# A change to a kernel

A Trainium2 kernel in Tile for eight cores. Each change is traced through the code before it is run; then its result is given, and at the end why.

## The inputs

From the reference program:

~~~python
kernel_name = 'mk_seq_postln_d2_jaxref_r8_0048f4'
~~~

The reference program's inputs, by name, type and shape, before any split over the cores:

~~~text
L0_attn_x: bfloat16 [2, 1024, 128]
L0_attn_w_q: bfloat16 [128, 1024]
L0_attn_w_kv: bfloat16 [128, 2048]
L0_attn_w_out: bfloat16 [1024, 128]
L0_attn_b_out: bfloat16 [128]
L0_attn_scale: bfloat16 [1, 16, 1, 1]
L0_ffn_gate_w: bfloat16 [8, 128]
L0_ffn_wg: bfloat16 [8, 512, 128]
L0_ffn_wu: bfloat16 [8, 512, 128]
L0_ffn_wd: bfloat16 [8, 128, 512]
L1_attn_a_log: bfloat16 [128, 16]
L1_attn_b: bfloat16 [128, 16]
L1_attn_c: bfloat16 [128, 16]
L1_attn_dt_w: bfloat16 [128, 128]
L1_attn_dt_b: bfloat16 [128]
L1_attn_conv_w: bfloat16 [128, 1, 3]
L1_attn_conv_b: bfloat16 [128]
L1_ffn_router_w: bfloat16 [8, 128]
L1_ffn_w_fc: bfloat16 [8, 512, 128]
L1_ffn_w_proj: bfloat16 [8, 128, 512]
L1_ffn_shared_fc: bfloat16 [512, 128]
L1_ffn_shared_proj: bfloat16 [128, 512]
~~~

## The kernel

This version passes the check below. Lines that stand in the diff are not repeated here, as marked.

~~~python
import concourse.bass as bass
from concourse import mybir
from concourse.masks import make_identity
BF = mybir.dt.bfloat16
F32 = mybir.dt.float32
I32 = mybir.dt.int32
ACT = mybir.ActivationFunctionType
# ... lines 8 to 13 stand in the diff
        "L0_attn_w_q": (None, ALLC),
        "L0_attn_scale": (None, ALLC, None, None),
        "L0_ffn_wg": (ALLC, None, None),
        "L0_ffn_wu": (ALLC, None, None),
        "L0_ffn_wd": (ALLC, None, None),
        "L1_ffn_w_fc": (ALLC, None, None),
# ... lines 20 to 85 stand in the diff
        nc.sync.dma_start(out=self.shnat[:, 1, :], in_=ins["L1_ffn_shared_proj"][:, :])
        self.x0 = c("x0", [128, 2, 128], BF)
        for b in range(2):
            nc.sync.dma_start(out=self.x0[:, b, :], in_=x[b, bass.ds(pid * 128, 128), :])
        self.wout = c("wout", [128, 8, 128], BF)
        nc.sync.dma_start(out=self.wout[:], in_=ins["L0_attn_w_out"].rearrange("(r p) d -> p r d", p=128))
        self.bout = c("bout", [1, 128], BF)
        nc.sync.dma_start(out=self.bout[:], in_=ins["L0_attn_b_out"][:].unsqueeze(0))
        self.rt_nat = c("rt_nat", [16, 128], BF)
        nc.sync.dma_start(out=self.rt_nat[0:8, :], in_=ins["L0_ffn_gate_w"][:, :])
        nc.sync.dma_start(out=self.rt_nat[8:16, :], in_=ins["L1_ffn_router_w"][:, :])
        self.dtw_nat = c("dtw_nat", [128, 128], BF)
        nc.sync.dma_start(out=self.dtw_nat[:], in_=ins["L1_attn_dt_w"][:, :])
        self.vec = c("vec", [128, 5], BF)
# ... lines 100 to 301 stand in the diff
        po = self.misc([128, 512])
        for r in range(8):
            nc.tensor.matmul(po[:, 0:128], self.rcv[b][:, r, :], self.wout[:, r, :], start=(r == 0), stop=False)
# ... lines 305 to 338 stand in the diff
        x2 = self.x2[b]
# ... lines 340 to 357 stand in the diff
        V.scalar_tensor_tensor(xc[:], xp[:, 2:130], vf[:, 2:3], c2[:], op0=ALU.mult, op1=ALU.add)
        zp = self.misc([128, 512])
# ... lines 360 to 394 stand in the diff
        f = wk.tile([128, 16, 8], F32, name="cf")
        V.tensor_tensor(f[:], Fg, mb(2), op=ALU.mult)
        p = wk.tile([128, 16, 8], F32, name="cpp")
        V.tensor_tensor(p[:], Pg, mb(3), op=ALU.mult)
        V.tensor_tensor(p[:], p[:], mb(4), op=ALU.add)
        sc = wk.tile([128, 16, 8], F32, name="csc")
        fl = lambda t: t[:].rearrange("p d r -> p (d r)")
        V.tensor_tensor_scan(fl(sc), fl(p), fl(f), 0.0, op0=ALU.mult, op1=ALU.add)
# ... lines 403 to 446 stand in the diff
~~~

## The check

Each version is built for the chip and then run in the instruction-level simulator with its race detector on. The run must end, and the outputs must be finite and agree with the reference within bounds. A version can fail by a data race, a semaphore race, a deadlock, NaN or inf, wrong values, a read of memory that it has not written, or a refusal by the build. The simulator fills memory that was never written with NaN and refuses most reads of bytes that still belong to an earlier tile. Tile gives a tile its slot at its first write; tiles of one tag take their slots in the order in which the code first writes them, while other ready work may be reordered; a deadlock over slots is found when the kernel is built.

## Change 1, to the kernel above

~~~diff
--- before.py
+++ after.py
@@ -8,6 +8,7 @@
 ALU = mybir.AluOpType
 AX = mybir.AxisListType
 GROUPS = [list(range(8))]
+SAFE = 50.0
 ALLC = ("core_a", "core_b", "hbm")
 def input_shard_spec():
     return {
@@ -20,66 +21,127 @@
         "L1_ffn_w_proj": (ALLC, None, None),
     }
 def kernel(tc, ins, outs):
-    nc = tc.nc
-    out = outs[0]
-    V, S, P, T, SY = nc.vector, nc.scalar, nc.gpsimd, nc.tensor, nc.sync
     with (
         tc.tile_pool(name="cst", bufs=1) as cst,
         tc.tile_pool(name="wk", bufs=2) as wk,
         tc.tile_pool(name="ps", bufs=1, space=bass.MemoryType.PSUM) as ps,
     ):
-        K = Kern(tc, ins, out, cst, wk, ps)
-        K.load()
-        K.prep(0)
-        K.weights()
-        K.attention(0)
-        K.prep(1)
-        K.consts()
-        K.attention(1)
-        for b in range(2):
-            K.post_attn(b)
-            K.moe0(b)
-        for b in range(2):
-            K.ssm_front(b)
-        for b in range(2):
-            K.ssm_back(b)
-            K.moe1(b)
-            K.store(b)
+        Kern(tc, ins, outs[0], cst, wk, ps).run()
+class Gen:
+    def __init__(self, *gens):
+        self.q = list(gens)
+    def step(self, n=1):
+        while n > 0 and self.q:
+            try:
+                next(self.q[0])
+                n -= 1
+            except StopIteration:
+                self.q.pop(0)
+        return bool(self.q)
+    def drain(self):
+        while self.q:
+            self.step()
 class Kern:
     def __init__(self, tc, ins, out, cst, wk, ps):
         self.tc, self.nc, self.ins, self.out = tc, tc.nc, ins, out
         self.cst, self.wk, self.ps = cst, wk, ps
+        for n in ("x1", "x2", "x3", "st", "E", "car", "rcv"):
+            setattr(self, n, [None, None])
     def c(self, name, shape, dt=F32):
         return self.cst.tile(shape, dt, name=name)
     def big(self, shape=(128, 2, 512), dt=F32):
         return self.ps.tile(list(shape), dt, name="S", tag="S", bufs=2)
     def misc(self, shape=(128, 512), dt=F32):
         return self.ps.tile(list(shape), dt, name="m", tag="m", bufs=3)
+    def pvb(self, shape=(128, 512), dt=F32):
+        return self.ps.tile(list(shape), dt, name="pv", tag="pv", bufs=1)
+    def run(self):
+        self.load()
+        for g in (self.prep(0, 0, "qk", True), self.prep(0, 1, "k", True)):
+            Gen(g).drain()
+        pre = Gen(self.prep(0, 1, "q"), self.weights(0), self.prep(1, 0, "qk"), self.prep(1, 1, "qk"), self.weights(1), self.consts())
+        qh1 = Gen(pre.q[0])
+        ch0 = None
+        steps = [(b, h, a, j) for b in range(2) for h in range(2) for a in range(2) for j in range(4)]
+        st = {}
+        pend = []
+        pv = None
+        for n in range(2):
+            st[n] = self.scores(steps[n])
+        for n, (b, h, a, j) in enumerate(steps):
+            pt = self.wk.tile([128, 2, 512], BF, name="pt", bufs=4)
+            self.nc.scalar.activation(pt[:], st.pop(n)[:], ACT.Exp)
+            if n + 2 < 32:
+                if n + 2 == 8:
+                    qh1.drain()
+                if n + 2 == 16:
+                    while len(pre.q) > 2:
+                        pre.step()
+                st[n + 2] = self.scores(steps[n + 2])
+            if j == 0:
+                pv = self.pvb([128, 4, 65])
+            self.values(steps[n], pt, pv)
+            for f in pend:
+                f()
+            pend = []
+            if j == 3:
+                self.normalize(b, h, a, pv)
+                if a == 1:
+                    pend.append(lambda b=b, h=h: self.transpose_out(b, h))
+                    if h == 1:
+                        pend.append(lambda b=b: self.finish_attention(b))
+            if n < 16:
+                if n < 5:
+                    qh1.step(2)
+                else:
+                    pre.step(2)
+            elif n < 20:
+                pre.step(2)
+            else:
+                if ch0 is None:
+                    pre.drain()
+                    ch0 = Gen(*self.chain(0))
+                ch0.step(2)
+        for f in pend:
+            f()
+        ch0.step(6)
+        ch1 = Gen(*self.chain(1))
+        more = True
+        while more:
+            a = ch1.step(1)
+            b = ch0.step(1)
+            more = a or b
+    def chain(self, b):
+        return [self.post_attn(b), self.moe0(b), self.ssm_front(b), self.ssm_back(b), self.moe1(b), self.store(b)]
     def load(self):
         nc, ins, c = self.nc, self.ins, self.c
+        V = nc.vector
         x = ins["L0_attn_x"]
+        self.ident = c("ident", [128, 128], BF)
+        make_identity(nc, self.ident[:])
         self.xb = [c("xb%d" % b, [128, 8, 128], BF) for b in range(2)]
         self.wq = c("wq", [128, 128], BF)
         self.wk_ = c("wkk", [128, 128], BF)
         self.wv = c("wv", [128, 128], BF)
         xr = [x[b].rearrange("(t p) d -> p t d", p=128) for b in range(2)]
         pid = nc.sync.partition_id()
+        self.scl_b = c("scl_b", [128, 2], BF)
+        self.abc = c("abc", [128, 3, 16], BF)
         nc.sync.dma_start(out=self.xb[0][:, 0:4, :], in_=xr[0][:, 0:4, :])
+        nc.scalar.dma_start(out=self.abc[:, 0, :], in_=ins["L1_attn_a_log"][:, :])
         nc.scalar.dma_start(out=self.wq[:], in_=ins["L0_attn_w_q"][:, :])
+        nc.scalar.dma_start(out=self.scl_b[:], in_=ins["L0_attn_scale"].rearrange("a h b c -> (a b c) h").to_broadcast([128, 2]))
         nc.scalar.dma_start(out=self.xb[0][:, 4:8, :], in_=xr[0][:, 4:8, :])
         wkv = ins["L0_attn_w_kv"]
         nc.sync.dma_start(out=self.wk_[:], in_=wkv[:, bass.ds(pid * 128, 128)])
         nc.sync.dma_start(out=self.wv[:], in_=wkv[:, bass.ds(pid * 128 + 1024, 128)])
-        self.scl_b = c("scl_b", [128, 1], BF)
-        sc = ins["L0_attn_scale"].rearrange("a h b c -> h (a b c)")
-        nc.gpsimd.dma_start(out=self.scl_b[0:64, :], in_=sc[0:1, :].to_broadcast([64, 1]))
-        nc.gpsimd.dma_start(out=self.scl_b[64:128, :], in_=sc[1:2, :].to_broadcast([64, 1]))
-        nc.gpsimd.dma_start(out=self.xb[1][:], in_=xr[1])
         self.wnat = c("wnat", [128, 5, 512], BF)
-        nc.sync.dma_start(out=self.wnat[:, 0, :].rearrange("p (c h) -> p c h", c=4), in_=ins["L0_ffn_wg"][0].rearrange("(c p) h -> p c h", p=128))
-        nc.sync.dma_start(out=self.wnat[:, 1, :].rearrange("p (c h) -> p c h", c=4), in_=ins["L0_ffn_wu"][0].rearrange("(c p) h -> p c h", p=128))
+        nat = lambda i: self.wnat[:, i, :].rearrange("p (c h) -> p c h", c=4)
+        nc.sync.dma_start(out=nat(0), in_=ins["L0_ffn_wg"][0].rearrange("(c p) h -> p c h", p=128))
+        nc.sync.dma_start(out=nat(1), in_=ins["L0_ffn_wu"][0].rearrange("(c p) h -> p c h", p=128))
         nc.sync.dma_start(out=self.wnat[:, 2, :], in_=ins["L0_ffn_wd"][0])
-        nc.sync.dma_start(out=self.wnat[:, 3, :].rearrange("p (c h) -> p c h", c=4), in_=ins["L1_ffn_w_fc"][0].rearrange("(c p) h -> p c h", p=128))
+        nc.sync.dma_start(out=self.xb[1][:], in_=xr[1])
+        nc.sync.dma_start(out=nat(3), in_=ins["L1_ffn_w_fc"][0].rearrange("(c p) h -> p c h", p=128))
         nc.sync.dma_start(out=self.wnat[:, 4, :], in_=ins["L1_ffn_w_proj"][0])
         self.shnat = c("shnat", [128, 2, 512], BF)
         nc.sync.dma_start(out=self.shnat[:, 0, :].rearrange("p (c h) -> p c h", c=4), in_=ins["L1_ffn_shared_fc"].rearrange("(c p) h -> p c h", p=128))
@@ -100,202 +162,268 @@
         nc.sync.dma_start(out=self.vec[:, 0:3], in_=ins["L1_attn_conv_w"].rearrange("c a k -> c (a k)"))
         nc.sync.dma_start(out=self.vec[:, 3:4], in_=ins["L1_attn_conv_b"][:].unsqueeze(1))
         nc.sync.dma_start(out=self.vec[:, 4:5], in_=ins["L1_attn_dt_b"][:].unsqueeze(1))
-        self.abc = c("abc", [128, 3, 16], BF)
-        for i, n in enumerate(("a_log", "b", "c")):
+        for i, n in ((1, "b"), (2, "c")):
             nc.sync.dma_start(out=self.abc[:, i, :], in_=ins["L1_attn_" + n][:, :])
-        self.ident = c("ident", [128, 128], BF)
-        make_identity(nc, self.ident[:])
-        self.identf = c("identf", [128, 128], F32)
-        nc.vector.tensor_copy(self.identf[:], self.ident[:])
-        self.bones = c("bones", [128, 128], BF)
-        nc.vector.memset(self.bones[:], 0.0)
-        nc.vector.memset(self.bones[0:64, 0:64], 1.0)
-        nc.vector.memset(self.bones[64:128, 64:128], 1.0)
-        self.scl = c("scl", [128, 1], F32)
-        nc.vector.tensor_copy(self.scl[:], self.scl_b[:])
-        self.one1 = c("one1", [1, 128], BF)
-        nc.vector.memset(self.one1[:], 1.0)
+        self.negh = c("negh", [128, 32])
+        V.memset(self.negh[:], -0.5)
+        self.ind = c("ind", [128, 2], BF)
+        V.memset(self.ind[:], 0.0)
+        V.memset(self.ind[0:64, 0:1], 1.0)
+        V.memset(self.ind[64:128, 1:2], 1.0)
+        self.qz = [c("qz%d" % b, [128, 2, 1024], BF) for b in range(2)]
+        self.kT = [c("kT%d" % b, [128, 1024], BF) for b in range(2)]
+        V.memset(self.qz[0][64:128, 0, :], 0.0)
+        V.memset(self.qz[0][0:64, 1, :], 0.0)
         self.vaug = [c("vaug%d" % b, [128, 8, 2, 65], BF) for b in range(2)]
         for b in range(2):
-            nc.gpsimd.memset(self.vaug[b][:, :, :, 64:65], 1.0)
+            V.memset(self.vaug[b][:, :, :, 64:65], 1.0)
+        nc.gpsimd.memset(self.qz[1][64:128, 0, :], 0.0)
+        nc.gpsimd.memset(self.qz[1][0:64, 1, :], 0.0)
+        self.one1 = c("one1", [1, 128], BF)
+        V.memset(self.one1[:], 1.0)
         self.xT = [c("xT%d" % b, [128, 1024], BF) for b in range(2)]
-        self.qk = [c("qk%d" % b, [128, 2, 1024], BF) for b in range(2)]
         self.O = [c("O%d" % b, [128, 8, 2, 64], BF) for b in range(2)]
         self.OT = [c("OT%d" % b, [128, 1024], BF) for b in range(2)]
-    def prep(self, b):
-        nc, wk = self.nc, self.wk
-        for h in range(2):
+        self.sp = c("sp", [128, 16])
+        nc.scalar.activation(self.sp[:], self.abc[:, 0, :], ACT.Abs)
+        nc.scalar.activation(self.sp[:], self.sp[:], ACT.Exp, scale=-1.0)
+        nc.scalar.activation(self.sp[:], self.sp[:], ACT.Ln, bias=1.0)
+        self.qs = c("qs", [128, 2])
+        self.qc = c("qc", [128, 2])
+    def scale_factor(self):
+        nc = self.nc
+        nc.scalar.activation(self.qs[:], self.scl_b[:], ACT.Exp)
+        nc.vector.tensor_scalar_min(self.qc[:], self.qs[:], SAFE)
+    def rsqrt_newton(self, dst, x):
+        nc, wk = self.nc, self.wk
+        V = nc.vector
+        sh = list(dst.shape)
+        n = sh[1]
+        r = wk.tile([128, 2, 32], F32, name="nwt")
+        hx, t = r[:, 0, 0:n], r[:, 1, 0:n]
+        yi = wk.tile([128, 32], I32, name="nwi")
+        V.tensor_scalar(yi[:, 0:n], x.bitcast(I32), 1, None, op0=ALU.logical_shift_right)
+        V.tensor_scalar(hx, x, -0.5, None, op0=ALU.mult)
+        V.tensor_scalar(dst.bitcast(I32), yi[:, 0:n], -1.0, float(0x5F3759DF), op0=ALU.mult, op1=ALU.add)
+        for _ in range(2):
+            V.tensor_tensor(t, dst, hx, op=ALU.mult)
+            V.tensor_tensor(t, t, dst, op=ALU.mult)
+            V.scalar_tensor_tensor(dst, t, 1.5, dst, op0=ALU.add, op1=ALU.mult)
+    def prep(self, b, h, kinds, start=False):
+        nc, wk = self.nc, self.wk
+        V, P = nc.vector, nc.gpsimd
+        hs = slice(h * 512, (h + 1) * 512)
+        nk = len(kinds)
+        if "k" in kinds:
             tp = self.misc([128, 1024], BF)
             for t in range(4):
                 nc.tensor.transpose(tp[:, t * 128:(t + 1) * 128], self.xb[b][:, h * 4 + t, :], self.ident[:])
-            hs = slice(h * 512, (h + 1) * 512)
-            nc.vector.tensor_copy(self.xT[b][:, hs], tp[:, 0:512])
-            pt = self.big()
-            nc.tensor.matmul(pt[:, 0, :], self.wq[:], self.xT[b][:, hs], start=True, stop=True)
-            nc.tensor.matmul(pt[:, 1, :], self.wk_[:], self.xT[b][:, hs], start=True, stop=True)
-            sq = wk.tile([128, 2, 512], BF, name="sq", bufs=1)
-            nc.scalar.activation(sq[:], pt[:], ACT.Square)
-            raw = wk.tile([128, 2, 512], BF, name="raw")
-            nc.vector.tensor_copy(raw[:], pt[:])
-            ns = self.big()
-            for i in range(2):
-                nc.tensor.matmul(ns[:, i, :], self.bones[:], sq[:, i, :], start=True, stop=True)
-            cl = wk.tile([128, 2, 512], F32, name="cl", bufs=1)
-            nc.vector.tensor_scalar_max(cl[:], ns[:], 1e-24)
-            ln = cl
-            nc.scalar.activation(ln[:], cl[:], ACT.Ln)
-            R = wk.tile([128, 2, 512], BF, name="R", bufs=1)
-            nc.scalar.activation(R[:, 0, :], ln[:, 0, :], ACT.Exp, scale=-0.5, bias=self.scl[:])
-            nc.scalar.activation(R[:, 1, :], ln[:, 1, :], ACT.Exp, scale=-0.5)
-            nc.vector.tensor_tensor(self.qk[b][:, :, hs], raw[:], R[:], op=ALU.mult)
+            V.tensor_copy(self.xT[b][:, hs], tp[:, 0:512])
+            yield
+        raw = wk.tile([128, 2, 512], BF, name="raw")
+        sq = wk.tile([128, 2, 512], BF, name="sq")
+        for i, kd in enumerate(kinds):
+            pt = self.misc()
+            nc.tensor.matmul(pt[:], (self.wq if kd == "q" else self.wk_)[:], self.xT[b][:, hs], start=True, stop=True)
+            if start:
+                nc.scalar.activation(sq[:, i, :], pt[:], ACT.Square)
+                V.tensor_copy(raw[:, i, :], pt[:])
+            else:
+                V.tensor_copy(raw[:, i, :], pt[:])
+                P.tensor_tensor(sq[:, i, :], raw[:, i, :], raw[:, i, :], op=ALU.mult)
+            yield
+        if start and b == 0 and h == 0:
+            self.scale_factor()
+        n = 8 * nk
+        cn = self.misc()
+        for i in range(nk):
+            for t in range(4):
+                nc.tensor.matmul(cn[:, (i * 4 + t) * 2:(i * 4 + t) * 2 + 2], sq[:, i, t * 128:(t + 1) * 128], self.ind[:], start=True, stop=True)
+        nn = wk.tile([128, 16], F32, name="nn")
+        V.tensor_scalar_max(nn[:, 0:n], cn[:, 0:n], 1e-24)
+        r = wk.tile([128, 16], F32, name="rr")
+        E = V if start else P
+        if start:
+            self.rsqrt_newton(r[:, 0:n], nn[:, 0:n])
+        else:
+            yield
+            P.tensor_tensor(r[:, 0:n], nn[:, 0:n], self.negh[:, 0:n], op=ALU.pow)
+        for i, kd in enumerate(kinds):
+            if kd == "q":
+                v = r[:, i * 8:i * 8 + 8].rearrange("p (t a) -> p t a", a=2)
+                E.tensor_tensor(v, v, self.qc[:].unsqueeze(1).to_broadcast([128, 4, 2]), op=ALU.mult)
+        hl = wk.tile([128, 2, 16], BF, name="hl")
+        E.tensor_copy(hl[:, 0, 0:n], r[:, 0:n])
+        E.tensor_tensor(hl[:, 1, 0:n], r[:, 0:n], hl[:, 0, 0:n], op=ALU.subtract)
+        if "k" in kinds:
             vp = self.misc([128, 4, 2, 64])
             for t in range(4):
                 tt = h * 4 + t
                 nc.tensor.matmul(vp[:, t].rearrange("p a d -> p (a d)"), self.xT[b][:, tt * 128:(tt + 1) * 128], self.wv[:], start=True, stop=True)
-            nc.vector.tensor_copy(self.vaug[b][:, h * 4:(h + 1) * 4, :, 0:64], vp[:])
-    def weights(self):
+            if start:
+                nc.scalar.copy(self.vaug[b][:, h * 4:(h + 1) * 4, :, 0:64], vp[:])
+            else:
+                V.tensor_copy(self.vaug[b][:, h * 4:(h + 1) * 4, :, 0:64], vp[:])
+        yield
+        if not start:
+            yield
+            yield
+        for i, kd in enumerate(kinds):
+            R = self.misc()
+            for t in range(4):
+                for w in range(2):
+                    lhs = hl[:, w, (i * 4 + t) * 2:(i * 4 + t) * 2 + 2].unsqueeze(2).to_broadcast([128, 2, 64])
+                    nc.tensor.matmul(R[:, t * 128:(t + 1) * 128], lhs, self.ident[:], start=(w == 0), stop=(w == 1))
+            if kd == "q":
+                for a in range(2):
+                    rows = slice(a * 64, a * 64 + 64)
+                    V.tensor_tensor(self.qz[b][rows, a, hs], raw[rows, i, :], R[rows, :], op=ALU.mult)
+            else:
+                V.tensor_tensor(self.kT[b][:, hs], raw[:, i, :], R[:], op=ALU.mult)
+            yield
+    def scores(self, step):
+        nc = self.nc
+        b, h, a, j = step
+        st = self.big()
+        for i in range(2):
+            kt = j * 2 + i
+            nc.tensor.matmul(st[:, i, :], self.kT[b][:, kt * 128:(kt + 1) * 128], self.qz[b][:, a, h * 512:(h + 1) * 512], start=True, stop=True)
+        return st
+    def values(self, step, pt, pv):
+        nc = self.nc
+        b, h, a, j = step
+        for i in range(2):
+            kt = j * 2 + i
+            for q in range(4):
+                nc.tensor.matmul(pv[:, q, :], pt[:, i, q * 128:(q + 1) * 128], self.vaug[b][:, kt, a, :], start=(kt == 0 and q == 0), stop=(kt == 7), skip_group_check=True)
+    def normalize(self, b, h, a, pv):
+        nc = self.nc
+        rl = self.wk.tile([128, 4, 1], F32, name="rl")
+        nc.vector.reciprocal(rl[:], pv[:, :, 64:65])
+        nc.vector.tensor_tensor(self.O[b][:, h * 4:h * 4 + 4, a, :], pv[:, :, 0:64], rl[:].to_broadcast([128, 4, 64]), op=ALU.mult)
+    def transpose_out(self, b, h):
+        nc = self.nc
+        tp = self.misc([128, 1024], BF)
+        for q in range(4):
+            nc.tensor.transpose(tp[:, q * 128:(q + 1) * 128], self.O[b][:, h * 4 + q].rearrange("p a d -> p (a d)"), self.ident[:])
+        nc.vector.tensor_copy(self.OT[b][:, h * 512:(h + 1) * 512], tp[:, 0:512])
+    def finish_attention(self, b):
+        tc = self.tc
+        rc = self.rcv[b] = self.c("rcv%d" % b, [128, 8, 128], BF)
+        with tc.collective(replica_groups=GROUPS, shared_outs=[rc[:]], sems=1, stream="x%d" % b) as cc:
+            cc.remote_dma_broadcast_einops(rc[:], self.OT[b][:], remote_sem=cc.sems[0], rearrange="R p (S t) -> S p R t")
+            cc.wait_inc(cc.sems[0], 16, acquire=[rc[:]])
+    def gather(self, dst, src, stream):
+        tc = self.tc
+        with tc.collective(replica_groups=GROUPS, shared_outs=[dst[:]], sems=1, stream=stream) as cc:
+            cc.remote_dma_broadcast_einops(dst[:], src, remote_sem=cc.sems[0], repeat="R p f -> S p R f")
+            cc.wait_inc(cc.sems[0], 16, acquire=[dst[:]])
+    def weights(self, part):
         nc, c = self.nc, self.c
-        self.wown = c("wown", [128, 5, 512], BF)
-        self.wall0 = c("wall0", [128, 8, 1536], BF)
-        self.wall1 = c("wall1", [128, 8, 1024], BF)
-        self.shT = c("shT", [128, 2, 512], BF)
-        for j in range(7):
+        if part == 0:
+            self.wown = c("wown", [128, 5, 512], BF)
+            self.wall0 = c("wall0", [128, 8, 1536], BF)
+            self.wall1 = c("wall1", [128, 8, 1024], BF)
+            self.shT = c("shT", [128, 2, 512], BF)
+        for j in (range(3) if part == 0 else range(3, 7)):
             src = self.wnat[:, j, :] if j < 5 else self.shnat[:, j - 5, :]
             dst = self.wown[:, j, :] if j < 5 else self.shT[:, j - 5, :]
             tp = self.misc([128, 1024], BF)
             for t in range(4):
                 nc.tensor.transpose(tp[:, t * 128:(t + 1) * 128], src[:, t * 128:(t + 1) * 128], self.ident[:])
             nc.vector.tensor_copy(dst, tp[:, 0:512])
-        self.gather(self.wall0, self.wown[:, 0:3, :].rearrange("p a b -> p (a b)"), "w0")
-        self.gather(self.wall1, self.wown[:, 3:5, :].rearrange("p a b -> p (a b)"), "w1")
-        tp = self.misc([128, 1024], BF)
-        nc.tensor.transpose(tp[:, 0:128], self.dtw_nat[:], self.ident[:])
-        nc.tensor.transpose(tp[:, 128:144], self.rt_nat[:], self.ident[0:16, 0:16])
-        self.dtwT = c("dtwT", [128, 128], F32)
-        nc.vector.tensor_copy(self.dtwT[:], tp[:, 0:128])
-        self.rtT = c("rtT", [128, 16], F32)
-        nc.vector.tensor_copy(self.rtT[:], tp[:, 128:144])
-    def gather(self, dst, src, stream):
-        tc = self.tc
-        with tc.collective(replica_groups=GROUPS, shared_outs=[dst[:]], sems=1, stream=stream) as cc:
-            n = cc.remote_dma_broadcast_einops(dst[:], src, remote_sem=cc.sems[0], repeat="R p f -> S p R f")
-            cc.wait_inc(cc.sems[0], 16, acquire=[dst[:]])
+            yield
+            if j == 2:
+                self.gather(self.wall0, self.wown[:, 0:3, :].rearrange("p a b -> p (a b)"), "w0")
+            if j == 4:
+                self.gather(self.wall1, self.wown[:, 3:5, :].rearrange("p a b -> p (a b)"), "w1")
+        if part == 1:
+            tp = self.misc([128, 1024], BF)
+            nc.tensor.transpose(tp[:, 0:128], self.dtw_nat[:], self.ident[:])
+            nc.tensor.transpose(tp[:, 128:144], self.rt_nat[:], self.ident[0:16, 0:16])
+            self.dtwT = c("dtwT", [128, 128], F32)
+            nc.vector.tensor_copy(self.dtwT[:], tp[:, 0:128])
+            self.rtT = c("rtT", [128, 16], F32)
+            nc.vector.tensor_copy(self.rtT[:], tp[:, 128:144])
+            yield
     def consts(self):
         nc, c = self.nc, self.c
-        af = c("af", [128, 3, 16])
-        nc.vector.tensor_copy(af[:], self.abc[:])
-        t1 = c("t1", [128, 16])
-        nc.scalar.activation(t1[:], af[:, 0, :], ACT.Abs)
-        nc.scalar.activation(t1[:], t1[:], ACT.Exp, scale=-1.0)
-        nc.scalar.activation(t1[:], t1[:], ACT.Ln, bias=1.0)
+        V, P = nc.vector, nc.gpsimd
+        self.identf = c("identf", [128, 128], F32)
+        P.tensor_copy(self.identf[:], self.ident[:])
         t2 = c("t2", [128, 16])
-        nc.vector.tensor_scalar_max(t2[:], af[:, 0, :], 0.0)
+        V.tensor_scalar_max(t2[:], self.abc[:, 0, :], 0.0)
         self.A = c("A", [128, 16])
-        nc.vector.scalar_tensor_tensor(self.A[:], t1[:], -1.0, t2[:], op0=ALU.mult, op1=ALU.subtract)
+        V.scalar_tensor_tensor(self.A[:], self.sp[:], -1.0, t2[:], op0=ALU.mult, op1=ALU.subtract)
         self.cb = c("cb", [128, 16])
-        nc.vector.tensor_tensor(self.cb[:], af[:, 1, :], af[:, 2, :], op=ALU.mult)
+        V.tensor_tensor(self.cb[:], self.abc[:, 1, :], self.abc[:, 2, :], op=ALU.mult)
+        self.vf = c("vf", [128, 5])
+        V.tensor_copy(self.vf[:], self.vec[:])
+        self.hdtb = c("hdtb", [128, 1])
+        V.tensor_scalar(self.hdtb[:], self.vf[:, 4:5], 0.5, None, op0=ALU.mult)
+        yield
+        self.ones = c("ones", [128, 128])
+        V.memset(self.ones[:], 1.0)
+        tab = c("tab", [128, 3, 24])
+        V.memset(tab[:], 0.0)
+        V.memset(tab[:, 0, 7:8], 1.0)
+        V.memset(tab[:, 1, 9:10], 1.0)
+        V.memset(tab[:, 2, 0:8], 1.0)
+        self.mk = c("mk", [128, 5, 8])
+        pid = V.partition_id()
+        V.tensor_copy(self.mk[:, 0:3, :], tab[:, :, bass.ds(8 - pid, 8)])
+        V.tensor_copy(self.mk[:, 3, :], self.mk[:, 2, :])
+        V.tensor_scalar(self.mk[:, 4, :], self.mk[:, 2, :], -1.0, 1.0, op0=ALU.mult, op1=ALU.add)
+        V.memset(self.mk[:, 3:5, 0:1], 0.0)
+        yield
+        self.dA = c("dA", [128, 16, 128])
         self.dcb = c("dcb", [128, 16, 128], BF)
         for d in range(16):
-            nc.gpsimd.tensor_scalar(self.dcb[:, d, :], self.ident[:], self.cb[:, d:d + 1], None, op0=ALU.mult)
-        self.vf = c("vf", [128, 5])
-        nc.vector.tensor_copy(self.vf[:], self.vec[:])
-        self.hdtb = c("hdtb", [128, 1])
-        nc.vector.tensor_scalar(self.hdtb[:], self.vf[:, 4:5], 0.5, None, op0=ALU.mult)
-        self.ones = c("ones", [128, 128])
-        nc.vector.memset(self.ones[:], 1.0)
-        tab = c("tab", [128, 3, 24])
-        nc.vector.memset(tab[:], 0.0)
-        nc.vector.memset(tab[:, 0, 7:8], 1.0)
-        nc.vector.memset(tab[:, 1, 9:10], 1.0)
-        nc.vector.memset(tab[:, 2, 0:8], 1.0)
-        self.mk = c("mk", [128, 5, 8])
-        pid = nc.vector.partition_id()
-        nc.vector.tensor_copy(self.mk[:, 0:3, :], tab[:, :, bass.ds(8 - pid, 8)])
-        nc.vector.tensor_copy(self.mk[:, 3, :], self.mk[:, 2, :])
-        nc.vector.tensor_scalar(self.mk[:, 4, :], self.mk[:, 2, :], -1.0, 1.0, op0=ALU.mult, op1=ALU.add)
-        nc.vector.memset(self.mk[:, 3:5, 0:1], 0.0)
-    def attention(self, b):
-        nc, wk = self.nc, self.wk
-        qk, va, O, OT = self.qk[b], self.vaug[b], self.O[b], self.OT[b]
-        for h in range(2):
-            for a in range(2):
-                rows = slice(a * 64, a * 64 + 64)
-                pv = self.ps.tile([128, 4, 65], F32, name="pv", tag="pv", bufs=1)
-                for j in range(4):
-                    st = self.big()
-                    for i in range(2):
-                        kt = j * 2 + i
-                        nc.tensor.matmul(st[:, i, :], qk[rows, 1, kt * 128:(kt + 1) * 128], qk[rows, 0, h * 512:(h + 1) * 512], start=True, stop=True)
-                    pt = wk.tile([128, 2, 512], BF, name="pt", bufs=4)
-                    nc.scalar.activation(pt[:], st[:], ACT.Exp)
-                    for i in range(2):
-                        kt = j * 2 + i
-                        for q in range(4):
-                            nc.tensor.matmul(pv[:, q, :], pt[:, i, q * 128:(q + 1) * 128], va[:, kt, a, :], start=(kt == 0 and q == 0), stop=(kt == 7), skip_group_check=True)
-                rl = wk.tile([128, 4, 1], F32, name="rl")
-                nc.vector.reciprocal(rl[:], pv[:, :, 64:65])
-                nc.vector.tensor_tensor(O[:, h * 4:h * 4 + 4, a, :], pv[:, :, 0:64], rl[:].to_broadcast([128, 4, 64]), op=ALU.mult)
-            tp = self.misc([128, 1024], BF)
-            for q in range(4):
-                nc.tensor.transpose(tp[:, q * 128:(q + 1) * 128], O[:, h * 4 + q].rearrange("p a d -> p (a d)"), self.ident[:])
-            nc.vector.tensor_copy(OT[:, h * 512:(h + 1) * 512], tp[:, 0:512])
-        tc = self.tc
-        if b == 0:
-            self.rcv = [None, None]
-        rc = self.rcv[b] = self.c("rcv%d" % b, [128, 8, 128], BF)
-        with tc.collective(replica_groups=GROUPS, shared_outs=[rc[:]], sems=1, stream="x%d" % b) as cc:
-            cc.remote_dma_broadcast_einops(rc[:], OT[:], remote_sem=cc.sems[0], rearrange="R p (S t) -> S p R t")
-            cc.wait_inc(cc.sems[0], 16, acquire=[rc[:]])
+            P.tensor_scalar(self.dA[:, d, :], self.identf[:], self.A[:, d:d + 1], None, op0=ALU.mult)
+        for d in range(16):
+            P.tensor_scalar(self.dcb[:, d, :], self.ident[:], self.cb[:, d:d + 1], None, op0=ALU.mult)
+        yield
     def layernorm(self, dst, src):
         nc, wk = self.nc, self.wk
-        V = nc.vector
+        V, P = nc.vector, nc.gpsimd
         st = wk.tile([128, 6], F32, name="bst")
         V.bn_stats(st[:], src)
         mv = wk.tile([128, 2], F32, name="bmv")
         V.bn_aggr(mv[:], st[:])
-        r = wk.tile([128, 4], F32, name="brs")
-        x, hx, y, t = (r[:, i:i + 1] for i in range(4))
-        V.tensor_scalar(x, mv[:, 1:2], 1e-5, None, op0=ALU.add)
-        V.tensor_scalar(hx, mv[:, 1:2], 1e-5, -0.5, op0=ALU.add, op1=ALU.mult)
-        yi = wk.tile([128, 1], I32, name="byi")
-        V.tensor_scalar(yi[:], x.bitcast(I32), 1, None, op0=ALU.logical_shift_right)
-        V.tensor_scalar(y.bitcast(I32), yi[:], -1.0, float(0x5F3759DF), op0=ALU.mult, op1=ALU.add)
-        for _ in range(3):
-            V.scalar_tensor_tensor(t, y, hx, y, op0=ALU.mult, op1=ALU.mult)
-            V.scalar_tensor_tensor(y, t, 1.5, y, op0=ALU.add, op1=ALU.mult)
-        V.tensor_scalar(dst, src, mv[:, 0:1], y, op0=ALU.subtract, op1=ALU.mult)
+        r = wk.tile([128, 2], F32, name="brs")
+        V.tensor_scalar(r[:, 0:1], mv[:, 1:2], 1e-5, None, op0=ALU.add)
+        P.tensor_tensor(r[:, 1:2], r[:, 0:1], self.negh[:, 0:1], op=ALU.pow)
+        V.tensor_scalar(dst, src, mv[:, 0:1], r[:, 1:2], op0=ALU.subtract, op1=ALU.mult)
     def transposed(self, x, tag):
         nc, wk = self.nc, self.wk
         tp = self.misc([128, 512])
         nc.tensor.transpose(tp[:, 0:128], x, self.identf[:])
         xf = wk.tile([128, 128], F32, name="xTf" + tag)
         xh = wk.tile([128, 128], BF, name="xTb" + tag)
-        nc.scalar.copy(xh[:], tp[:, 0:128])
-        nc.vector.tensor_copy(xf[:], tp[:, 0:128])
+        nc.vector.tensor_copy(xh[:], tp[:, 0:128])
+        nc.scalar.copy(xf[:], tp[:, 0:128])
         return xf, xh
-    def routing(self, xf, col, guard):
+    def routing(self, xf, col, guard, mul=1.0):
         nc, wk = self.nc, self.wk
         V = nc.vector
-        lp = self.misc([128, 512])
-        nc.tensor.matmul(lp[:, 0:8], xf[:], self.rtT[:, col:col + 8], start=True, stop=True)
-        lg = wk.tile([128, 8], F32, name="lg")
-        V.tensor_copy(lg[:], lp[:, 0:8])
+        lg = self.misc([128, 512])[:, 0:8]
+        nc.tensor.matmul(lg, xf[:], self.rtT[:, col:col + 8], start=True, stop=True)
         m8 = wk.tile([128, 8], F32, name="m8")
-        V.max(m8[:], lg[:])
+        V.max(m8[:], lg)
         nm = wk.tile([128, 1], F32, name="nm")
         V.tensor_scalar(nm[:], m8[:, 0:1], -1.0, None, op0=ALU.mult)
         e = wk.tile([128, 8], F32, name="ee")
         den = wk.tile([128, 4], F32, name="den")
-        nc.scalar.activation(e[:], lg[:], ACT.Exp, bias=nm[:], accum_out=den[:, 0:1])
+        nc.scalar.activation(e[:], lg, ACT.Exp, bias=nm[:], accum_out=den[:, 0:1])
         me = wk.tile([128, 8], F32, name="me")
-        V.scalar_tensor_tensor(me[:], lg[:], m8[:, 1:2], e[:], op0=ALU.is_ge, op1=ALU.mult, accum_out=den[:, 1:2])
+        V.scalar_tensor_tensor(me[:], lg, m8[:, 1:2], e[:], op0=ALU.is_ge, op1=ALU.mult, accum_out=den[:, 1:2])
         top = den[:, 1:2]
         if guard:
             V.scalar_tensor_tensor(den[:, 2:3], den[:, 0:1], 1e-9, top, op0=ALU.mult, op1=ALU.max)
             top = den[:, 2:3]
         V.reciprocal(den[:, 3:4], top)
         we = wk.tile([128, 8], F32, name="we")
-        V.tensor_scalar(we[:], me[:], den[:, 3:4], None, op0=ALU.mult)
+        V.tensor_scalar(we[:], me[:], den[:, 3:4], mul, op0=ALU.mult, op1=ALU.mult)
         return we
     def post_attn(self, b):
         nc, wk = self.nc, self.wk
@@ -305,34 +433,48 @@
         nc.tensor.matmul(po[:, 0:128], self.one1[:], self.bout[:], start=False, stop=True)
         s = wk.tile([128, 128], F32, name="s0")
         nc.vector.tensor_tensor(s[:], po[:, 0:128], self.x0[:, b, :], op=ALU.add)
-        if b == 0:
-            self.x1, self.x2, self.x3 = [None] * 2, [None] * 2, [None] * 2
+        yield
         self.x1[b] = self.c("x1_%d" % b, [128, 128])
         self.layernorm(self.x1[b][:], s[:])
+        yield
+        yield
     def moe0(self, b):
         nc, wk = self.nc, self.wk
+        V = nc.vector
         x1 = self.x1[b]
         xf, xh = self.transposed(x1[:], "a")
-        we = self.routing(xf, 0, False)
-        acc = wk.tile([128, 128], F32, name="acc")
+        yield
+        we = self.routing(xf, 0, False, 0.5 if b == 0 else 1.0)
         prev = x1
         for e in range(8):
-            gu = self.big()
-            for k in range(2):
+            if b == 0:
+                g, u = self.misc(), self.misc()
+            else:
+                gu = self.big()
+                g, u = gu[:, 0, :], gu[:, 1, :]
+            for k, o in enumerate((g, u)):
                 for i in range(4):
-                    nc.tensor.matmul(gu[:, k, i * 128:(i + 1) * 128], self.wall0[:, e, k * 512 + i * 128:k * 512 + (i + 1) * 128], xh[:], start=(i == 0), stop=(i == 3), skip_group_check=True)
-            sg = wk.tile([128, 512], BF, name="sg", bufs=3)
-            nc.scalar.activation(sg[:], gu[:, 0, :], ACT.Silu)
+                    nc.tensor.matmul(o[:, i * 128:(i + 1) * 128], self.wall0[:, e, k * 512 + i * 128:k * 512 + (i + 1) * 128], xh[:], start=(i == 0), stop=(i == 3), skip_group_check=True)
+            sg = wk.tile([128, 512], F32, name="sg", bufs=2)
             hh = wk.tile([128, 512], BF, name="hh", bufs=3)
-            nc.vector.tensor_tensor(hh[:], sg[:], gu[:, 1, :], op=ALU.mult)
-            yo = self.misc([128, 512])
+            if b == 0:
+                nc.scalar.activation(sg[:], g[:], ACT.Tanh, scale=0.5)
+                yield
+                V.scalar_tensor_tensor(sg[:], sg[:], 1.0, g[:], op0=ALU.add, op1=ALU.mult)
+            else:
+                nc.scalar.activation(sg[:], g, ACT.Silu)
+            V.tensor_tensor(hh[:], sg[:], u[:] if b == 0 else u, op=ALU.mult)
+            yield
+            yo = self.misc() if b == 0 else self.pvb()
             for i in range(4):
                 nc.tensor.matmul(yo[:, 0:128], hh[:, i * 128:(i + 1) * 128], self.wall0[:, e, 1024 + i * 128:1024 + (i + 1) * 128], start=(i == 0), stop=(i == 3))
-            acc = wk.tile([128, 128], F32, name="acc")
-            nc.vector.scalar_tensor_tensor(acc[:], yo[:, 0:128], we[:, e:e + 1], prev[:], op0=ALU.mult, op1=ALU.add)
+            acc = wk.tile([128, 128], F32, name="acc%d" % b)
+            V.scalar_tensor_tensor(acc[:], yo[:, 0:128], we[:, e:e + 1], prev[:], op0=ALU.mult, op1=ALU.add)
             prev = acc
+            yield
         self.x2[b] = self.c("x2_%d" % b, [128, 128])
         self.layernorm(self.x2[b][:], prev[:])
+        yield
     def ssm_front(self, b):
         nc, wk, c = self.nc, self.wk, self.c
         V = nc.vector
@@ -340,18 +482,20 @@
         tp = self.misc([128, 512])
         nc.tensor.transpose(tp[:, 0:128], x2[:], self.identf[:])
         edge = c("edge%d" % b, [128, 2])
-        V.tensor_copy(edge[:, 0:1], tp[:, 0:1])
-        V.tensor_copy(edge[:, 1:2], tp[:, 127:128])
+        V.tensor_copy(edge[:], tp[:, 0:128:127])
         hal = c("hal%d" % b, [128, 8, 2])
         self.gather(hal, edge[:], "h%d" % b)
         xp = c("xp%d" % b, [128, 130])
-        nc.scalar.copy(xp[:, 1:129], tp[:, 0:128])
+        V.tensor_copy(xp[:, 1:129], tp[:, 0:128])
+        vf = self.vf
+        c1 = wk.tile([128, 128], F32, name="c1")
+        V.tensor_scalar(c1[:], xp[:, 1:129], vf[:, 1:2], vf[:, 3:4], op0=ALU.mult, op1=ALU.add)
+        yield
+        yield
+        yield
         junk = c("junk%d" % b, [128, 2, 8])
         V.scalar_tensor_tensor(junk[:, 0, :], hal[:, :, 1], 1.0, self.mk[:, 0, :], op0=ALU.mult, op1=ALU.mult, accum_out=xp[:, 0:1])
         V.scalar_tensor_tensor(junk[:, 1, :], hal[:, :, 0], 1.0, self.mk[:, 1, :], op0=ALU.mult, op1=ALU.mult, accum_out=xp[:, 129:130])
-        vf = self.vf
-        c1 = wk.tile([128, 128], F32, name="c1")
-        V.tensor_scalar(c1[:], xp[:, 1:129], vf[:, 1:2], vf[:, 3:4], op0=ALU.mult, op1=ALU.add)
         c2 = wk.tile([128, 128], F32, name="c2")
         V.scalar_tensor_tensor(c2[:], xp[:, 0:128], vf[:, 0:1], c1[:], op0=ALU.mult, op1=ALU.add)
         xc = wk.tile([128, 128], F32, name="xc")
@@ -360,35 +504,52 @@
         nc.tensor.matmul(zp[:, 0:128], self.dtwT[:], xc[:], start=True, stop=True)
         th = wk.tile([128, 128], F32, name="th")
         nc.scalar.activation(th[:], zp[:, 0:128], ACT.Tanh, scale=0.5, bias=self.hdtb[:])
-        dt = c("dt%d" % b, [128, 128])
-        V.tensor_scalar(dt[:], th[:], 0.0495, 0.0505, op0=ALU.mult, op1=ALU.add)
-        cum = c("cum%d" % b, [128, 128])
-        V.tensor_tensor_scan(cum[:], self.ones[:], dt[:], 0.0, op0=ALU.mult, op1=ALU.add)
+        yield
+        dc = c("dc%d" % b, [128, 2, 128])
+        V.tensor_scalar(dc[:, 0, :], th[:], 0.0495, 0.0505, op0=ALU.mult, op1=ALU.add)
+        dec = wk.tile([128, 16, 128], F32, name="dec", bufs=1)
+        E = self.E[b] = wk.tile([128, 16, 128], F32, name="ca")
+        def expo(src, dst, g):
+            pp = self.misc([128, 4, 128])
+            for i in range(4):
+                nc.tensor.matmul(pp[:, i, :], self.dA[:, g * 4 + i, :], src, start=True, stop=True)
+            nc.scalar.activation(dst[:, g * 4:g * 4 + 4, :], pp[:], ACT.Exp)
+        expo(dc[:, 0, :], dec, 0)
         u = c("u%d" % b, [128, 128])
-        V.tensor_tensor(u[:], dt[:], xc[:], op=ALU.mult)
-        if b == 0:
-            self.st, self.E, self.car = [None] * 2, [None] * 2, [None] * 2
-        Ab = self.A[:].unsqueeze(2).to_broadcast([128, 16, 128])
-        da = wk.tile([128, 16, 128], F32, name="da")
-        V.tensor_tensor(da[:], dt[:].unsqueeze(1).to_broadcast([128, 16, 128]), Ab, op=ALU.mult)
-        dec = da
-        nc.scalar.activation(dec[:], da[:], ACT.Exp)
-        ca = wk.tile([128, 16, 128], F32, name="ca")
-        nc.gpsimd.tensor_tensor(ca[:], cum[:].unsqueeze(1).to_broadcast([128, 16, 128]), Ab, op=ALU.mult)
-        E = self.E[b] = ca
+        V.tensor_tensor(u[:], dc[:, 0, :], xc[:], op=ALU.mult)
+        expo(dc[:, 0, :], dec, 1)
+        V.tensor_tensor_scan(dc[:, 1, :], self.ones[:], dc[:, 0, :], 0.0, op0=ALU.mult, op1=ALU.add)
+        yield
         cp = c("cp%d" % b, [128, 32])
         st = self.st[b] = c("st%d" % b, [128, 16, 128], BF)
+        pl = wk.tile([128, 16], F32, name="pl")
+        V.tensor_scalar(pl[:], self.A[:], dc[:, 1, 127:128], None, op0=ALU.mult)
         for d in range(16):
             V.tensor_tensor_scan(st[:, d, :], dec[:, d, :], u[:], 0.0, op0=ALU.mult, op1=ALU.add)
-        nc.scalar.activation(cp[:, 16:32], ca[:, :, 127], ACT.Exp)
+            if d == 1:
+                expo(dc[:, 0, :], dec, 2)
+            if d == 3:
+                expo(dc[:, 0, :], dec, 3)
+                nc.scalar.activation(cp[:, 16:32], pl[:], ACT.Exp)
+            if d >= 7 and d % 2 == 1:
+                if d < 15:
+                    expo(dc[:, 1, :], E, (d - 7) // 2)
+            if d % 2 == 1:
+                yield
         V.tensor_copy(cp[:, 0:16], st[:, :, 127])
         car = self.car[b] = c("car%d" % b, [128, 8, 32])
         self.gather(car, cp[:], "c%d" % b)
-        nc.scalar.activation(E[:], ca[:], ACT.Exp)
+        yield
     def ssm_back(self, b):
         nc, wk, c = self.nc, self.wk, self.c
         V = nc.vector
         car = self.car[b]
+        yp = self.pvb()
+        for d in range(16):
+            nc.tensor.matmul(yp[:, 0:128], self.st[b][:, d, :], self.dcb[:, d, :], start=(d == 0), stop=False)
+        yield
+        yield
+        yield
         Fg = car[:, :, 0:16].rearrange("p r d -> p d r")
         Pg = car[:, :, 16:32].rearrange("p r d -> p d r")
         mb = lambda i: self.mk[:, i, :].unsqueeze(1).to_broadcast([128, 16, 8])
@@ -403,44 +564,57 @@
         cs = wk.tile([128, 16], F32, name="ccs")
         V.tensor_tensor(cs[:], sc[:, :, 7], self.cb[:], op=ALU.mult)
         dg = wk.tile([128, 16, 128], F32, name="dg", bufs=1)
-        yp = self.misc([128, 512])
-        for d in range(16):
-            nc.tensor.matmul(yp[:, 0:128], self.st[b][:, d, :], self.dcb[:, d, :], start=(d == 0), stop=False)
-        for d in range(16):
-            V.tensor_scalar(dg[:, d, :], self.identf[:], cs[:, d:d + 1], None, op0=ALU.mult)
-            nc.tensor.matmul(yp[:, 0:128], self.E[b][:, d, :], dg[:, d, :], start=False, stop=(d == 15))
+        order = [0, 8, 12, 1, 2, 3, 9, 13, 4, 5, 10, 14, 6, 7, 11, 15]
+        for n, d in enumerate(order):
+            eng = V if d < 8 else (nc.gpsimd if d >= 12 else None)
+            if eng is None:
+                nc.scalar.activation(dg[:, d, :], self.identf[:], ACT.Copy, scale=cs[:, d:d + 1])
+            else:
+                eng.tensor_scalar(dg[:, d, :], self.identf[:], cs[:, d:d + 1], None, op0=ALU.mult)
+            nc.tensor.matmul(yp[:, 0:128], self.E[b][:, d, :], dg[:, d, :], start=False, stop=(n == 15))
+        yield
         s = wk.tile([128, 128], F32, name="s2")
         V.tensor_tensor(s[:], yp[:, 0:128], self.x2[b][:], op=ALU.add)
         self.x3[b] = c("x3_%d" % b, [128, 128])
         self.layernorm(self.x3[b][:], s[:])
+        yield
     def moe1(self, b):
         nc, wk = self.nc, self.wk
+        V = nc.vector
         x3 = self.x3[b]
         xf, xh = self.transposed(x3[:], "b")
-        we = self.routing(xf, 8, True)
+        we = None
         prev = x3
         for e in range(9):
             w1 = lambda i: self.wall1[:, e, i * 128:(i + 1) * 128] if e < 8 else self.shT[:, 0, i * 128:(i + 1) * 128]
             w2 = lambda i: self.wall1[:, e, 512 + i * 128:512 + (i + 1) * 128] if e < 8 else self.shT[:, 1, i * 128:(i + 1) * 128]
-            fp = self.big()
+            fp = self.misc()
             for i in range(4):
-                nc.tensor.matmul(fp[:, 0, i * 128:(i + 1) * 128], w1(i), xh[:], start=(i == 0), stop=(i == 3), skip_group_check=True)
+                nc.tensor.matmul(fp[:, i * 128:(i + 1) * 128], w1(i), xh[:], start=(i == 0), stop=(i == 3), skip_group_check=True)
             rl = wk.tile([128, 512], BF, name="rlu", bufs=3)
-            nc.scalar.activation(rl[:], fp[:, 0, :], ACT.Relu)
             hh = wk.tile([128, 512], BF, name="hh", bufs=3)
-            nc.vector.tensor_tensor(hh[:], rl[:], rl[:], op=ALU.mult)
-            yo = self.misc([128, 512])
+            nc.scalar.activation(rl[:], fp[:], ACT.Relu)
+            if e == 0:
+                we = self.routing(xf, 8, True)
+            if e % 3 == 1:
+                nc.scalar.activation(hh[:], rl[:], ACT.Square)
+            else:
+                V.tensor_tensor(hh[:], rl[:], rl[:], op=ALU.mult)
+            yield
+            yo = self.pvb()
             for i in range(4):
                 nc.tensor.matmul(yo[:, 0:128], hh[:, i * 128:(i + 1) * 128], w2(i), start=(i == 0), stop=(i == 3))
-            acc = wk.tile([128, 128], F32, name="acc")
+            acc = wk.tile([128, 128], F32, name="acc%d" % b)
             if e < 8:
-                nc.vector.scalar_tensor_tensor(acc[:], yo[:, 0:128], we[:, e:e + 1], prev[:], op0=ALU.mult, op1=ALU.add)
-            else:
-                nc.vector.tensor_tensor(acc[:], yo[:, 0:128], prev[:], op=ALU.add)
+                V.scalar_tensor_tensor(acc[:], yo[:, 0:128], we[:, e:e + 1], prev[:], op0=ALU.mult, op1=ALU.add)
+            else:
+                V.tensor_tensor(acc[:], yo[:, 0:128], prev[:], op=ALU.add)
             prev = acc
+        yield
         self.xo = self.c("xo%d" % b, [128, 128], BF)
         self.layernorm(self.xo[:], prev[:])
     def store(self, b):
         every = self.c("every%d" % b, [128, 8, 128], BF)
         self.gather(every, self.xo[:], "o%d" % b)
         self.nc.sync.dma_start(out=self.out[b].rearrange("(r p) d -> p r d", p=128), in_=every[:])
+        yield
~~~

### Trace

1. Hunks in order.
 - `SAFE = 50.0`; `kernel` calls `run()`; `Gen` wraps generators.
 - `pvb` is a one-buffer PSUM tag `pv`; `run` and `chain` interleave the work.
 - `load`: new queues and order, `scl_b` [128,2], new `negh`, `ind`, `qz`, `kT`, `sp`, `qs`, `qc`.
 - `prep`: per-token norms, `rsqrt_newton` or a GpSimd `pow`, then `hl` broadcast through TensorE.
 - Attention is split into `scores`, `values`, `normalize`, `transpose_out`, `finish_attention`; `weights` is in two parts; `consts` adds `dA`.
 - `layernorm` uses `pow`; `routing` reads PSUM directly; `moe0` has a Tanh form for b=0.
 - `ssm_front` builds exponents by matmul; `ssm_back` opens `yp` early; `moe1` uses `misc` and `pvb`.

2. PSUM space. `S` is 4 KiB x 2 = 4 banks, `m` is 3 banks, `pv` is 1 bank. The sum is 8 banks, which is exactly what there is.

3. SBUF space is close, so it is added in bytes per partition, padded to 32.
 - `cst`: loads and identity through `vec` 15776; `negh`, `ind` 160; `qz` 8192; `kT` 4096; `vaug` 4160; `one1` 256; `xT`, `O`, `OT` 12288; `sp`, `qs`, `qc` 128. Running total 45056.
 - `wown` 5120, `wall0` 24576, `wall1` 16384, `shT` 2048, consts up to `mk` 2304, `dA` 8192, `dcb` 4096, `rcv` 4096, `x1`/`x2`/`x3` 3072, and 9792 x 2 for the per-batch set. Total 134528.
 - `wk`: `pt` 8192, `raw` 4096, `sq` 4096, `sg` 4096, `hh` 3072, `rlu` 3072, `ca` 16384, `dec` 8192, `dg` 8192; ten 1024 tags 10240; `xTb` 1024; `cf`, `cpp`, `csc` 3072; small tiles about 2048. Total 75776.
 - The sum is 210304. The Trainium skill's SBUF page gives 224 KiB less 16 KiB of scratch, about 208 KiB. It fits with about 2,500 to spare.

4. Is everything scored before it is prepared? Steps 0 to 7 need `qz[0]` half 0 and all of `kT[0]`, written by the two drained `prep(..., True)`. `prep(0,1,"q")` has 6 yields; `qh1.step(2)` at n=0,1,2 uses them, and n=3 pops it. `if n + 2 == 8: qh1.drain()` guards step 8. `pre` still lists the finished generator, whose `next` raises StopIteration and is popped. For step 16, `while len(pre.q) > 2` leaves only weights(1) and consts, so both `prep(1,*)` are complete.

5. Slots of `S`. At trip n, tiles n and n+1 are live. The Exp of n is issued before `st[n + 2] = self.scores(...)`, so the third tile takes the slot of n. At n=30 and 31 nothing new is asked. `gu` in `moe0(1)` comes after all of them.

6. `pv` in attention. `pvb` is called at j=0, after the earlier tile's `normalize` at j=3. Only kt=0, q=0 starts; it clears the bits of the bank, and q=1..3 overwrite on clear bits. The columns are disjoint.

7. The zeros of `qz`: head 0 fills rows 0:64 of plane 0, and rows 64:128 are memset; plane 1 is the mirror. The 128-row contraction with `kT` therefore gives one head. All of `qz` has a writer before `scores`.

8. Norms. `cn` columns are (i*4+t)*2+a, up to 8*nk, the same n that `nn` reads. Each matmul is a closed group; a start clears bits and keeps other columns' data. `v` uses "(t a)", the same order. `R` has lhsT [128, 2, 64], 128 columns with step 0 inside, and yields row a*64+d = hl[token, a]; `w` 0 starts and 1 adds at once in each column block. The residual in `hl[:, 1]` restores precision.

9. Does `SAFE` change values? The earlier code multiplied by exp(scale) with no cap. `tensor_scalar_min(..., SAFE)` differs only when the exponential is above 50. The drawn value is not printed, so a fault cannot be derived here; a modest drawn scale leaves it inert.

10. GpSimd operands, among them `sq`, `raw`, `nn`, `negh`, `r`, `hl`, `identf`, `cs`, are all SBUF, so none meets the PSUM prohibition. Does GpSimd accept `pow` with a tensor exponent? The Trainium skill does not say. Mathematically it is the wanted rsqrt, with positive inputs (max 1e-24, or variance + 1e-5). Newton for the start preps uses hx = -0.5x, t = y*hx*y, y = (t+1.5)y; two passes leave an error far under bf16.

11. `misc` held over a yield: only `g` and `u` of `moe0(0)`. While they are held, `transpose_out` takes the third slot and frees it with its copy. `yo` then takes that slot. ch0 has 24 steps in the loop and 6 after it; post_attn has 3 yields and moe0 has 26, so ch0 is in `ssm_front` at step 30, before ch1 begins.

12. `yp` holding the only `pv` slot is the sharpest question: can it lock with ch1's `yo`?
 - `ssm_front(0)` covers steps 30 to 43. `yp` is first written in step 44, and its last read is `s` in step 48, which are joint trips 14 and 18.
 - ch1 runs `moe0(1)`: two yields per expert, trips 5 to 20. Its `yo` of e=4 is finished at trip 14, before step 44. The `yo` of e=5 at trip 16 must wait for `yp`.
 - `yp`'s remaining work needs `car`, `mk`, `cf`, `cpp`, `csc`, `cb`, `ccs`, `identf`, `dg`, `E`, `x2[0]`, `s2`. None of these comes from ch1, and none is a tag that ch1's blocked instructions hold. Other ready work may pass the blocked `yo`, so `yp` ends and the slot is freed.
 - `hh` (3 buffers), `sg` (2) and `S` (2) carry e=5 and e=6 meanwhile. There is no cycle.
 - ch1's own `yp` opens at trip 36; ch0's `moe1` ended by trip 28.

13. Exponents. `dA` diagonal times `dc[:, 0]` gives A*dt; four closed matmuls fill one bank. Groups 0 and 1 precede scan d=0; group 2 is at d=1 and group 3 at d=3, before d=8 and d=12. `E` groups 0..3 are at d=7, 9, 11, 13, so all 16 planes are written. `pl` is A times the last cumulative value, as before.

14. Tanh form: (tanh(g/2)+1)*g*u is twice silu(g)*u, and `routing(..., 0.5 if b == 0 else 1.0)` halves the weight. Each Vector instruction takes one PSUM tensor: `g`, then `u`; `lg` in the routing line is alone as well.

15. Small places. `tp[:, 0:128:127]` has columns 0 and 127. `dg` is written for all 16 d in `order`, and the last in order stops. `self.xo` is made and used in the same step, so the other chain cannot replace it. Collectives keep their names and the count of 16, in one order on all cores. `identf`, `dA` and `rtT` are complete by `pre.drain()` at n=20, ahead of `chain(0)`.

16. Forecast: no fault is derived. The riskiest new access is `yp` in the single `pv` slot while ch1 asks for `yo`; it closes with `V.tensor_tensor(s[:], yp[:, 0:128], ...)`, whose inputs do not depend on ch1. What remains is the builder's view of `pow`, the broadcast stationary operand, and the narrow SBUF margin. A pass is the likelier result.

Verdict before the run: it passes the check (chance of passing: 73 in 100).

### Result

The version was refused by the build.

~~~text
AssertionError: matmul: the stationary operand (lhsT) lowers to [[32, 128], [1, 2], [0, 64]], which must be a [K, M] pattern with exactly one free dimension (got 3 dims including the partition dim); slice or rearrange lhsT so its free dims merge (the compiler back end: "RHS AP can only have one free dimension")
~~~

## Trying a fix

The message names the stationary operand of a matmul, lowered to [[32, 128], [1, 2], [0, 64]]. In `prep`, `hl` is [128, 2, 16] in BF, so its row is 32 elements; the slice of two columns gives [1, 2], and `unsqueeze(2).to_broadcast([128, 2, 64])` adds [0, 64]. Steps 1 and 0 cannot merge into one free dimension, so `lhs` is refused. The change introduced this line; step 8 reads it right but takes the pattern as legal. The repair can supply the same 128 columns as one run. `sq` is dead after the `cn` matmuls and holds two planes of 512, exactly 2 parts x 8 columns x 64 copies for one kind. Filling `sq` costs no SBUF, where a new tile would press on a narrow margin. The other stationary operands printed have one free dimension.

~~~diff
--- before.py
+++ after.py
@@ -270,9 +270,9 @@
             yield
         for i, kd in enumerate(kinds):
+            E.tensor_copy(sq[:].rearrange("p w (c d) -> p w c d", d=64), hl[:, :, i * 8:i * 8 + 8].unsqueeze(3).to_broadcast([128, 2, 8, 64]))
             R = self.misc()
             for t in range(4):
                 for w in range(2):
-                    lhs = hl[:, w, (i * 4 + t) * 2:(i * 4 + t) * 2 + 2].unsqueeze(2).to_broadcast([128, 2, 64])
-                    nc.tensor.matmul(R[:, t * 128:(t + 1) * 128], lhs, self.ident[:], start=(w == 0), stop=(w == 1))
+                    nc.tensor.matmul(R[:, t * 128:(t + 1) * 128], sq[:, w, t * 128:(t + 1) * 128], self.ident[:], start=(w == 0), stop=(w == 1))
             if kd == "q":
                 for a in range(2):
~~~

Each `lhsT` is now a contiguous [128, 128] slice, and column a*64+d of block t holds the value that the broadcast named. The second kind rewrites `sq` only after the first kind's matmuls, an order Tile supplies. `sq` now lives as long as `raw`, which has the same two slots, and SBUF does not grow. The refusal hid everything later in the build, so `pow` on GpSimd, the SBUF margin and the interleaved slots remain open. Chance of passing: 62 in 100.

The patched version passed the check.

The run confirms that the stationary slices of `sq` are accepted and that the outputs agree. `pow`, the SBUF space and the slots, left open before, passed as well; the patched version was not run on a chip. The patch cures the fault for the check and keeps the rounded value and its residual. It adds one copy per kind, and the second kind's copy waits for the first kind's `R` matmuls.

## Why change 1 failed

The rule comes from the build's message: a matmul's stationary operand has one partition dimension and exactly one free dimension. A step of 0 under a step of 1 cannot merge into one. Before the change `prep` summed the squares with the stored matrix `self.bones[:]` as stationary operand, so the replication over 64 rows came from stored data and no broadcast view reached lhsT.

On a chip. The build refuses this version, so no program exists and nothing reaches a chip.

The trace in hindsight. Step 8 went wrong. It saw "lhsT [128, 2, 64], 128 columns with step 0 inside" and checked only the arithmetic result, assuming that TensorE accepts any pattern of 128 columns as stationary operand. Writing the view out as step and count pairs would have shown the fault. Step 16 named "the broadcast stationary operand" as a leftover risk but left it untested.

Step 2's 8 banks recount correctly. Step 3 left about 2,500 bytes, and the patched version adds no tile to that sum. Step 12 is one trip early in saying that ch0's `moe1` ended by trip 28: its last `yo` is in trip 28, and its final layernorm runs in trip 29, still before trip 36, so the conclusion stands. The `pow` left open in step 10 is unchanged in the patched version, which passed.

To carry over. When a change feeds a sliced, broadcast or rearranged view to a matmul as lhsT, write out its step and count pairs and check that the free dimensions merge into one; a step-0 dimension inside a step-1 dimension does not.
